# A change to a kernel

A Trainium2 kernel in raw Bass. Each change is traced through the code before it is run; then its result is given, and at the end why.

## The inputs

From the reference program:

~~~python
kernel_name = 'mk_adaln_ffn_d1_seqx_r2_fff9f0'
~~~

The reference program's inputs, by name, type and shape:

~~~text
x: float32 [4, 1024, 512]
cond_256: float32 [4, 128]
L0_cond_q_right: float32 [4, 128]
L0_cond_spectral_gate: float32 [1, 1, 1, 128]
L0_ffn_gate_w: float32 [8, 512]
L0_ffn_fc1_w: float32 [8, 2048, 512]
L0_ffn_fc1_b: float32 [8, 1, 2048]
L0_ffn_fc2_w: float32 [8, 2048, 512]
L0_ffn_fc2_b: float32 [8, 1, 512]
~~~

## The kernel

This version passes the check below. Parts that the changes do not touch are left out, as marked.

~~~python
from contextlib import ExitStack
import concourse.bass as bass
from concourse import mybir
F32 = mybir.dt.float32
F32R = mybir.dt.float32r
I32 = mybir.dt.int32
BF16 = mybir.dt.bfloat16
ACT = mybir.ActivationFunctionType
ALU = mybir.AluOpType
X = mybir.AxisListType.X
ds = bass.ds
P = 128
def program(nc, x, cond, q_right, spectral, gate_w, fc1_w, fc1_b, fc2_w, fc2_b, out):
    B, S, D = x.shape
    E, H, _ = fc1_w.shape
    TOKENS = B * S
    TOPK = 2
    CAP = TOPK * (TOKENS // E)
    Q = D // P
    TJ = TOKENS // P
    HT = H // P
    SLAB = 512
    SB = SLAB // P
    SLABS = CAP // SLAB
    BLOCKS = E * CAP // P
    NS = E * SLABS
    STEPS = SLABS * HT
    AHEAD = 2
    RAW = 2
    HALF = SLAB // 2
    ROT_AT = (4, 6, 9, 11)
    FINISH_AT = (8, 13)
    PRE_AT = (7, 10, 12, 14)
    XC = 4
    CHUNKS = TJ // XC
    XBUF = 4
    LAG = 3
    UNITS = CHUNKS * Q
    JH = TJ // 2
    FIRST = 3 * SLABS
    BLK = 32
    W1_DMAS = P // BLK
    SKIP = 2 * TOKENS
    x_rows = x.rearrange("b s d -> (b s) d")
    x_tiles = x_rows.rearrange("(p j) d -> p j d", j=TJ)
    out_rows = out.rearrange("b s d -> (b s) d")
    out_tiles = out_rows.rearrange("(p j) d -> p j d", j=TJ)
    w1_rows = fc1_w.rearrange("e h d -> (e h) d")
    w2_rows = fc2_w.rearrange("e h d -> (e h) d")
    b2_rows = fc2_b.rearrange("e a d -> (e a) d")
    gates_dram = nc.dram_tensor("gates_dram", [TOKENS * E, 1], F32, kind="Internal").ap()
    ctx = ExitStack()
    with ctx:
        def sb(name, shape, dt=F32, where=ctx):
            return where.enter_context(nc.sbuf_tensor(name, shape, dt))
        def sem(name):
            return ctx.enter_context(nc.semaphore(name))
        ident = sb("ident", [P, P])
        rot = sb("rot", [P, Q, Q])
        b1T = sb("b1T", [P, E * HT])
        gather_row = sb("gather_row", [P, BLOCKS], I32)
# ... lines 62 to 65 left out
        w1_raw = sb("w1_raw", [P, RAW, D])
# ... lines 67 to 104 left out
        before = sb("before", [P, P], where=early)
# ... lines 106 to 134 left out
        yT_hi = sb("yT_hi", [P, 2, Q, SLAB], F32R)
        yT_lo = sb("yT_lo", [P, 2, Q, SLAB], F32R)
        h_hi = sb("h_hi", [P, 2, SLAB], F32R)
        h_lo = sb("h_lo", [P, 2, SLAB], F32R)
        h_full = sb("h_full", [P, SLAB])
        x_blk = sb("x_blk", [P, 2, D])
        y_half = sb("y_half", [P, Q, HALF])
        y_half2 = sb("y_half2", [P, Q, HALF])
        rows = sb("rows", [P, SB, D])
        b2_bc = sb("b2_bc", [P, D])
        gate_now = sb("gate_now", [P, SB])
        gather_now = sb("gather_now", [P, 2, SB], I32)
        scatter_now = sb("scatter_now", [P, 2, SB], I32)
        gate_at_now = sb("gate_at_now", [P, 2, SB], I32)
        b1_next = sb("b1_next", [P, HT])
        b1_now = sb("b1_now", [P, HT])
        eo = ctx.enter_context(nc.psum_tensor("eo", [P, SB, D], F32))
        hp = ctx.enter_context(nc.psum_tensor("hp", [P, 2, SLAB], F32))
        wp = ctx.enter_context(nc.psum_tensor("wp", [P, Q, P], F32))
        xp = ctx.enter_context(nc.psum_tensor("xp", [P, 2, HALF], F32))
# ... lines 155 to 164 left out
        x_in0 = [sem(f"x_in0_{q}") for q in range(Q)]
        x_in = [x_in0] + [[sem(f"x_in{c}")] for c in range(1, CHUNKS)]
        x0_in = [sem(f"x0_in{b}") for b in range(SB)]
        out_init = sem("out_init")
        w1_in = [sem(f"w1_in{c}") for c in range(RAW)]
        w2_in = [sem(f"w2_in{c}") for c in range(RAW)]
        consts_ready, pool_chain, now_ready = sem("consts_ready"), sem("pool_chain"), sem("now_ready")
        small_T, b1_T, b1_kept = sem("small_T"), sem("b1_T"), sem("b1_kept")
        squares_ready, norms_ready, grot_ready = sem("squares_ready"), sem("norms_ready"), sem("grot_ready")
        xT_ps, xT_hi_ready, xT_ready, xT_used = sem("xT_ps"), sem("xT_hi_ready"), sem("xT_ready"), sem("xT_used")
        logitsT_kept, logits_T = sem("logitsT_kept"), sem("logits_T")
        y0_begun, part_ready = sem("y0_begun"), sem("part_ready")
        shifted, exps_ready, counts_ready, ahead_ready = (
            sem("shifted"), sem("exps_ready"), sem("counts_ready"), sem("ahead_ready"))
        gates_ready, gates_stored = sem("gates_ready"), sem("gates_stored")
        hot_t_ready, hots_p_ready = sem("hot_t_ready"), sem("hots_p_ready")
        hots_ready, hots_used, slots_ready = sem("hots_ready"), sem("hots_used"), sem("slots_ready")
        tables_ready, signs_ready = sem("tables_ready"), sem("signs_ready")
        dve_chain = sem("dve_chain")
        w1_T, w1_hi_ready, w1_ready = sem("w1_T"), sem("w1_hi_ready"), sem("w1_ready")
        w2_hi_ready, w2_ready = sem("w2_hi_ready"), sem("w2_ready")
        blk_in = [sem(f"blk_in{c}") for c in range(2)]
        x_T, rotated, y_hi_ready, y_ready = sem("x_T"), sem("rotated"), sem("y_hi_ready"), sem("y_ready")
        fc1_done, fc2_done = sem("fc1_done"), sem("fc2_done")
        h_hi_ready, h_full_ready, h_ready = sem("h_hi_ready"), sem("h_full_ready"), sem("h_ready")
        rows_in, b2_in, rows_out = sem("rows_in"), sem("b2_in"), sem("rows_out")
        pre_done, sums_ready, b1_taken, b1_found = (
            sem("pre_done"), sem("sums_ready"), sem("b1_taken"), sem("b1_found"))
        def experts(eng, body):
            with eng.Fori(0, E - 1) as e:
                body(e, False)
            body(E - 1, True)
        block = ctx.enter_context(nc.Block())
        @block.sync
        def _(sp):
            sp.dma_start(small[0:Q, :], cond).then_inc(small_in, 16)
            sp.dma_start(small[Q:2 * Q, :], q_right).then_inc(small_in, 16)
            sp.dma_start(small[2 * Q:2 * Q + 1, :], spectral.rearrange("a b c d -> (a b c) d")).then_inc(small_in, 16)
            sp.dma_start(gw_nat[:, :], gate_w).then_inc(gw_in, 16)
            for q in range(Q):
                sp.dma_start(x_all[:, 0:XC, q * P:(q + 1) * P], x_tiles[:, 0:XC, q * P:(q + 1) * P]).then_inc(x_in0[q], 16)
            sp.dma_start(b1_nat[:, :], fc1_b.rearrange("e a (t p) -> (e a t) p", p=P)).then_inc(b1_in, 16)
            for c in range(1, CHUNKS):
                tiles = slice(XC * c, XC * (c + 1))
                sp.dma_start(x_all[:, tiles, :], x_tiles[:, tiles, :]).then_inc(x_in[c][0], 16)
            def load_w1(row, c):
                tile = w1_rows[ds(row, P), :].rearrange("(hq r) (k dq c) -> dq r k hq c", r=BLK, k=Q, c=BLK)
                for dq in range(P // BLK):
                    part = w1_raw[dq * BLK:(dq + 1) * BLK, c, :].rearrange("r (k hq c) -> r k hq c", k=Q, c=BLK)
                    sp.dma_start(part, tile[dq]).then_inc(w1_in[c], 16)
            for n in range(RAW):
                load_w1(n * P, n)
                sp.dma_start(w2_raw[:, n, :], w2_rows[n * P:(n + 1) * P, :]).then_inc(w2_in[n], 16)
            for c in range(CHUNKS):
                tiles = slice(XC * c, XC * (c + 1))
                for arrived in x_in[c]:
                    sp.wait_ge(arrived, 16)
                sp.dma_start(out_tiles[:, tiles, :], x_all[:, tiles, :]).then_inc(out_init, 16)
            with sp.Fori(1, E * HT // RAW) as m:
                for c in range(RAW):
                    sp.wait_ge(w1_T, RAW * m + (c - RAW + 1))
                    load_w1(m * (RAW * P) + c * P, c)
                    sp.wait_ge(w2_ready, RAW * m + (c - RAW + 1))
                    sp.dma_start(w2_raw[:, c, :], w2_rows[ds(m * (RAW * P) + c * P, P), :]).then_inc(w2_in[c], 16)
        @block.gpsimd
        def _(pool):
            chain = [0]
            def link(ins):
                chain[0] += 1
                ins.then_inc(pool_chain, 1)
                pool.wait_ge(pool_chain, chain[0])
            link(pool.memset(ident[:, :], 0.0))
            pool.affine_select(out=ident[:, :], in_=ident[:, :], compare_op=ALU.not_equal, fill=1.0, base=0,
                               pattern=[[-1, P]], channel_multiplier=1).then_inc(consts_ready, 1)
            link(pool.memset(sign[:, :, :, :], 1.0))
            NEGATIVE = (((0, 1), (0, 2), (0, 3), (1, 2), (2, 3), (3, 1)), ((1, 0), (1, 2), (2, 0), (2, 3), (3, 0), (3, 1)))
            for a in range(2):
                for i, j in NEGATIVE[a]:
                    ins = pool.memset(sign[:, a, i, j:j + 1], -1.0)
            ins.then_inc(signs_ready, 1)
            pool.iota(part_i[:, :], pattern=[[0, 1]], base=0, channel_multiplier=1)
            pool.iota(j1[:, :], pattern=[[1, TJ]], base=1, channel_multiplier=0, allow_small_or_imprecise_dtypes=True)
            pool.iota(first_i[:, :], pattern=[[-1, E]], base=E, channel_multiplier=0)
            pool.iota(expert_i[:, :], pattern=[[1, E], [0, BLOCKS // E]], base=0, channel_multiplier=0)
            pool.iota(base_i[:, :], pattern=[[CAP, E]], base=0, channel_multiplier=0).then_inc(consts_ready, 1)
            pool.iota(value[:, :, :], pattern=[[1, P], [0, TJ]], base=0, channel_multiplier=0,
                      allow_small_or_imprecise_dtypes=True)
# ... lines 252 to 254 left out
            pool.affine_select(out=before[:, :], in_=ones[:, :], compare_op=ALU.is_gt, fill=0.0, base=0,
                               pattern=[[1, P]], channel_multiplier=-1).then_inc(consts_ready, 1)
            pool.wait_ge(slots_ready, 1)
            for b in range(SB):
                pool.indirect_dma_start(
                    rows[:, b, :], None, x_rows,
                    bass.IndirectOffsetOnAxis(ap=gather_row[:, b:b + 1], axis=0)).then_inc(x0_in[b], 16)
            pool.wait_ge(gates_ready, 1)
            pool.dma_start(gates_dram.rearrange("(p j e) a -> p j (e a)", j=TJ, e=E), gm[:, :, :]).then_inc(gates_stored, 16)
            pool.wait_ge(tables_ready, 1)
            def take_rows(s, par):
                pool.tensor_copy(gather_now[:, par, :], gather_row[:, ds(SB * s, SB)]).then_inc(now_ready, 1)
                pool.tensor_copy(scatter_now[:, par, :], scatter_row[:, ds(SB * s, SB)]).then_inc(now_ready, 1)
                pool.tensor_copy(gate_at_now[:, par, :], gate_row[:, ds(SB * s, SB)]).then_inc(now_ready, 1)
                pool.wait_ge(now_ready, 3 * (s + 1))
                pool.nop(nofuse=True)
            def gather_x(s, par, u, first=False):
                if not first:
                    pool.wait_ge(x_T, 4 * s + 2 * u)
                    pool.nop(nofuse=True)
                for bb in range(2):
                    b = 2 * u + bb
                    pool.indirect_dma_start(
                        x_blk[:, bb, :], None, x_rows,
                        bass.IndirectOffsetOnAxis(ap=gather_now[:, par, b:b + 1], axis=0)).then_inc(blk_in[bb], 16)
            def gather_rows(par):
                for b in range(SB):
                    pool.indirect_dma_start(
                        rows[:, b, :], None, out_rows,
                        bass.IndirectOffsetOnAxis(ap=gather_now[:, par, b:b + 1], axis=0)).then_inc(rows_in, 16)
                    pool.indirect_dma_start(
                        gate_now[:, b:b + 1], None, gates_dram,
                        bass.IndirectOffsetOnAxis(ap=gate_at_now[:, par, b:b + 1], axis=0)).then_inc(rows_in, 16)
            take_rows(0, 0)
            take_rows(1, 1)
            gather_x(1, 1, 0, first=True)
            pool.dma_start(b2_bc[:, :], b2_rows[0:1, :].partition_broadcast(P)).then_inc(b2_in, 16)
            pool.wait_ge(gates_stored, 16)
            pool.wait_ge(out_init, 16 * CHUNKS)
            pool.wait_ge(x_T, SB)
            gather_rows(0)
            gather_x(1, 1, 1)
            def expert(e, last):
                for half in range(SLABS):
                    s = e * SLABS + half
                    end = last and half == SLABS - 1
                    for b in range(SB):
                        pool.wait_ge(sums_ready, SB * (s + 1) + b + 1)
                        pool.nop(nofuse=True)
                        pool.indirect_dma_start(
                            out_rows, bass.IndirectOffsetOnAxis(ap=scatter_now[:, half, b:b + 1], axis=0),
                            rows[:, b, :], None, bounds_check=TOKENS - 1, oob_is_err=False).then_inc(rows_out, 16)
                    pool.wait_ge(rows_out, (s + 1) * (16 * SB))
                    pool.nop(nofuse=True)
                    if not (last and half >= SLABS - 2):
                        take_rows(s + 2, half)
                        gather_x(s + 2, half, 0)
                    if not end:
                        if half == SLABS - 1:
                            pool.dma_start(b2_bc[:, :], b2_rows[ds(e + 1, 1), :].partition_broadcast(P)
                                           ).then_inc(b2_in, 16)
                        gather_rows((half + 1) % 2)
                    if not (last and half >= SLABS - 2):
# ... lines 318 to 320 left out
        def _(act):
            act.wait_ge(squares_ready, 1)
            act.activation(nrm[:, 2:4], nrm[:, 0:2], ACT.Sqrt).then_inc(norms_ready, 1)
            def keep_logits(g):
                act.wait_ge(xT_used, Q * (g + 1))
                if g >= 2:
                    act.wait_ge(logits_T, g - 1)
                act.activation(logitsT[:, g % 2, :], hp[0:2 * E, g % 2, :], ACT.Copy).then_inc(logitsT_kept, 1)
# ... lines 329 to 337 left out
            act.activation(ex[:, :, :], dl[:, :, :], ACT.Exp).then_inc(exps_ready, 1)
            act.wait_ge(consts_ready, 2)
            act.wait_ge(part_ready, 1)
            for c in range(2 * TOPK):
# ... lines 342 to 347 left out
            def make_tile(e, hh, n, c):
                act.wait_ge(w1_T, n + 1)
                act.activation(w1T_hi[:, hh, :, :], w1_turned[:, c, :, :], ACT.Copy).then_inc(w1_hi_ready, 1)
                act.wait_ge(w2_in[c], 16 * e * (HT // RAW) + 16 * (hh // RAW + 1))
                act.activation(w2_hi[:, hh, :], w2_raw[:, c, :], ACT.Copy).then_inc(w2_hi_ready, 1)
            def hidden(g, hh, first=0):
                c = hh % 2
                act.wait_ge(fc1_done, g + 1)
                if first == 0:
                    act.wait_ge(fc2_done, g * SB)
                act.activation(h_hi[:, c, :], hp[:, c, :], ACT.Relu, bias=b1_now[:, hh:hh + 1]).then_inc(h_hi_ready, 1)
                if first < 2:
                    act.wait_ge(h_ready, g + 1)
                act.activation(h_full[:, :], hp[:, c, :], ACT.Relu, bias=b1_now[:, hh:hh + 1]).then_inc(h_full_ready, 1)
            def split_y(s, par, u):
                act.wait_ge(rotated, 8 * s + 4 * u + (4 - 8 + FIRST))
                act.activation(yT_hi[:, par, :, u * HALF:(u + 1) * HALF], y_half[:, :, :], ACT.Copy
                               ).then_inc(y_hi_ready, 1)
            for n in range(AHEAD):
                make_tile(0, n, n, n)
            for u, y in enumerate((y_half, y_half2)):
                act.wait_ge(x_T, 2 * (u + 1))
                for i in range(Q):
                    act.activation(y[:, i, :], eo_half[:, 4 * u, :], ACT.Copy, scale=rot[:, i, 0:1]).then_inc(y0_begun, 1)
            for u, y in enumerate((y_half, y_half2)):
                act.wait_ge(rotated, 3 * (u + 1))
                act.activation(yT_hi[:, 0, :, u * HALF:(u + 1) * HALF], y[:, :, :], ACT.Copy).then_inc(y_hi_ready, 1)
            act.wait_ge(b1_kept, 1)
            act.activation(b1_now[:, :], b1T[:, 0:HT], ACT.Copy).then_inc(b1_taken, 1)
            act.wait_ge(b1_taken, 1)
            hidden(0, 0, first=2)
            def expert(e, last):
                for half in range(SLABS):
                    for hh in range(HT):
# ... lines 382 to 387 left out
                        if not (end and hh == HT - 1):
                            if hh == HT - 1 and half == SLABS - 1:
                                act.wait_ge(b1_found, e + 1)
                                act.wait_ge(h_full_ready, g + 1)
                                act.activation(b1_now[:, :], b1_next[:, :], ACT.Copy).then_inc(b1_taken, 1)
                                act.wait_ge(b1_taken, e + 2)
                            hidden(g + 1, (hh + 1) % HT)
                        if half == SLABS - 1 and hh == HT // 2 and not last:
                            act.activation(b1_next[:, :], b1T[:, ds((e + 1) * HT, HT)], ACT.Copy).then_inc(b1_found, 1)
                        if hh in FINISH_AT and not end:
                            split_y(e * SLABS + half + 1, (half + 1) % 2, FINISH_AT.index(hh))
            experts(act, expert)
        @block.vector
        def _(dve):
            chain = [0]
            def link(ins):
                chain[0] += 1
                ins.then_inc(dve_chain, 1)
                dve.wait_ge(dve_chain, chain[0])
            dve.wait_ge(small_T, 1)
# ... lines 408 to 410 left out
            link(dve.tensor_reduce(nrm[:, 0:2], sq[:, :, :], X, ALU.add))
            dve.tensor_scalar(nrm[:, 0:2], nrm[:, 0:2], 1e-8, None, ALU.add).then_inc(squares_ready, 1)
            dve.wait_ge(norms_ready, 1)
            link(dve.reciprocal(nrm[:, 0:2], nrm[:, 2:4]))
# ... lines 415 to 417 left out
            MOVES = ((0, slice(0, 4), slice(0, 4)), (1, slice(0, 4, 2), slice(1, 4, 2)), (1, slice(1, 4, 2), slice(0, 4, 2)),
# ... lines 419 to 440 left out
            dve.tensor_copy(b1T[:, :], b1_ps).then_inc(b1_kept, 1)
            dve.wait_ge(consts_ready, 2)
            dve.tensor_copy(part_f[:, :], part_i[:, :]).then_inc(part_ready, 1)
            dve.tensor_copy(first_f[:, :], first_i[:, :]).then_inc(h_ready, 1)
            dve.tensor_copy(expert_f[:, :], expert_i[:, :])
            link(dve.tensor_copy(base_f[:, :], base_i[:, :]))
            for u in range(UNITS):
                dve.wait_ge(xT_hi_ready, u + 1)
                dve.tensor_tensor(xT_lo[:, u % XBUF, :], eo[:, u % Q, :], xT_hi[:, u % XBUF, :].bitcast(F32), ALU.subtract
                                  ).then_inc(xT_ready, 1)
            def per_e(ap):
                return ap.unsqueeze(2).to_broadcast([P, TJ, E])
            mx, sm, v1, v2, w1m, w2m, gs, g1, g2 = (st[:, k, :] for k in range(9))
# ... lines 454 to 464 left out
            for k, (v, w) in enumerate(((v1, w1m), (v2, w2m))):
# ... lines 466 to 471 left out
                if k == 0:
                    link(dve.scalar_tensor_tensor(score[:, :, :], hot_k, -2.0, score[:, :, :], ALU.mult, ALU.add))
            dve.wait_ge(consts_ready, 3)
            link(dve.tensor_tensor_scan(cnt[:, :, :].rearrange("p k j -> p (k j)"),
                                        carry[:, :, :].rearrange("p k j -> p (k j)"),
# ... lines 477 to 491 left out
            link(dve.tensor_scalar(b_i[:, :], slot_i[:, :], P - 1, None, ALU.bitwise_and))
            dve.tensor_copy(q_f[:, :, :].rearrange("p k j -> p (k j)"), q_i[:, :]).then_inc(sums_ready, SB)
            link(dve.tensor_copy(b_f[:, :, :].rearrange("p k j -> p (k j)"), b_i[:, :]))
            for c in range(2 * TOPK):
# ... lines 496 to 504 left out
                dve.tensor_tensor(hot_q[:, k, 0, :, js], hot_t[:, c % 2, :, :],
                                  j1[:, js].unsqueeze(1).to_broadcast([P, BLOCKS, JH]), ALU.mult).then_inc(hots_ready, 1)
            link(dve.tensor_tensor(gs, v1, v2, ALU.add))
            link(dve.reciprocal(gs, gs))
# ... lines 509 to 511 left out
            link(dve.tensor_tensor(wt[:, :, :], hot[:, 1, :, :].rearrange("p e j -> p j e"), per_e(g2), ALU.mult))
            dve.tensor_tensor(gm[:, :, :], gm[:, :, :], wt[:, :, :], ALU.add).then_inc(gates_ready, 1)
            dve.wait_ge(hots_used, 2 * TOPK)
            link(dve.tensor_copy(j_part[:, :], token_ps[:, 0, :]))
            link(dve.scalar_tensor_tensor(token1[:, :], token_ps[:, 1, :], float(TJ), j_part[:, :], ALU.mult, ALU.add))
            dve.tensor_scalar(gather_row[:, :], token1[:, :], -1.0, 0.0, ALU.add, ALU.max).then_inc(slots_ready, 1)
            dve.tensor_scalar(gate_f[:, :], token1[:, :], -1.0, 0.0, ALU.add, ALU.max)
            link(dve.tensor_scalar(skip[:, :], token1[:, :], 0.0, float(SKIP), ALU.is_equal, ALU.mult))
# ... lines 520 to 522 left out
            def turn_tile(e, hh, n, c):
                dve.wait_ge(w1_in[c], 16 * W1_DMAS * (e * (HT // RAW) + (hh // RAW + 1)))
                dve.wait_ge(w1_ready, n - 1)
                dve.transpose(w1_turned[:, c, :, :].rearrange("p q n -> p (q n)"), w1_raw[:, c, :]).then_inc(w1_T, 1)
            def make_tile(hh, n, c):
                dve.wait_ge(w1_hi_ready, n + 1)
                dve.tensor_tensor(w1T_lo[:, hh, :, :], w1_turned[:, c, :, :], w1T_hi[:, hh, :, :].bitcast(F32), ALU.subtract
                                  ).then_inc(w1_ready, 1)
                dve.wait_ge(w2_hi_ready, n + 1)
                dve.tensor_tensor(w2_lo[:, hh, :], w2_raw[:, c, :], w2_hi[:, hh, :].bitcast(F32), ALU.subtract
                                  ).then_inc(w2_ready, 1)
            def hidden_low(g, c):
                dve.wait_ge(h_full_ready, g + 1)
                dve.tensor_tensor(h_lo[:, c, :], h_full[:, :], h_hi[:, c, :].bitcast(F32), ALU.subtract
                                  ).then_inc(h_ready, 1)
            def rotate(s, k, jj):
                j = 2 * (k % 2) + jj
                if jj == 0:
                    dve.wait_ge(x_T, 4 * s + k + 1)
                for i in range(Q):
                    if j == 0:
                        if i == 0:
                            dve.wait_ge(y_ready, 2 * s + k // 2)
                        ins = dve.tensor_scalar(y_half[:, i, :], xp[:, jj, :], rot[:, i, j:j + 1], None, ALU.mult)
                    else:
                        if i == 0:
                            dve.wait_ge(rotated, 8 * s + 2 * k + (jj - 8 + FIRST))
                        ins = dve.scalar_tensor_tensor(y_half[:, i, :], xp[:, jj, :], rot[:, i, j:j + 1],
                                                       y_half[:, i, :], ALU.mult, ALU.add)
                ins.then_inc(rotated, 1)
            def split_y(s, par, u, y=y_half):
                dve.wait_ge(y_hi_ready, 2 * s + u + 1)
                dst = slice(u * HALF, (u + 1) * HALF)
                dve.tensor_tensor(yT_lo[:, par, :, dst], y[:, :, :], yT_hi[:, par, :, dst].bitcast(F32),
                                  ALU.subtract).then_inc(y_ready, 1)
            for n in range(AHEAD):
                dve.wait_ge(w1_in[n], 16 * W1_DMAS)
                dve.transpose(w1_turned[:, n, :, :].rearrange("p q n -> p (q n)"), w1_raw[:, n, :]).then_inc(w1_T, 1)
                make_tile(n, n, n)
            def add_component(u, y, j, n):
                if n:
                    dve.wait_ge(rotated, 3 * u + n)
                for i in range(Q):
                    if n == 0:
                        dve.wait_ge(y0_begun, Q * u + i + 1)
                    ins = dve.scalar_tensor_tensor(y[:, i, :], eo_half[:, 4 * u + j, :], rot[:, i, j:j + 1], y[:, i, :],
                                                   ALU.mult, ALU.add)
                ins.then_inc(rotated, 1)
            add_component(0, y_half, 2, 0)
            add_component(0, y_half, 3, 1)
            add_component(0, y_half, 1, 2)
            add_component(1, y_half2, 2, 0)
            split_y(0, 0, 0)
            add_component(1, y_half2, 3, 1)
            add_component(1, y_half2, 1, 2)
            split_y(0, 0, 1, y_half2)
            hidden_low(0, 0)
            def expert(e, last):
                for half in range(SLABS):
                    s = e * SLABS + half
                    end = last and half == SLABS - 1
                    for hh in range(HT):
                        g = e * STEPS + half * HT + hh
                        tile = e * HT + hh + AHEAD
                        if half == 0 and hh + AHEAD < HT:
                            turn_tile(e, hh + AHEAD, tile, hh % RAW)
                            make_tile(hh + AHEAD, tile, hh % RAW)
                        if half == SLABS - 1 and hh + AHEAD >= HT and not last:
                            turn_tile(e + 1, hh + AHEAD - HT, tile, hh % RAW)
                            make_tile(hh + AHEAD - HT, tile, hh % RAW)
                        if not end:
                            for k, at in enumerate(ROT_AT):
                                if hh in (at, at + 1):
                                    rotate(s + 1, k, hh - at)
                            if hh in FINISH_AT:
                                split_y(s + 1, (half + 1) % 2, FINISH_AT.index(hh))
                        if hh in PRE_AT:
                            b = PRE_AT.index(hh)
                            if b == 0:
                                dve.wait_ge(rows_in, (s + 1) * (32 * SB))
                                dve.wait_ge(b2_in, 16 * (e + 1))
                            dve.scalar_tensor_tensor(rows[:, b, :], b2_bc[:, :], gate_now[:, b:b + 1], rows[:, b, :],
                                                     ALU.mult, ALU.add).then_inc(pre_done, 1)
                        if not (end and hh == HT - 1):
                            hidden_low(g + 1, (hh + 1) % 2)
                        if hh == HT - 1:
                            for b in range(SB):
                                dve.wait_ge(fc2_done, (g + 1) * SB + b + 1)
                                dve.wait_ge(pre_done, SB * s + b + 1)
                                dve.scalar_tensor_tensor(rows[:, b, :], eo[:, b, :], gate_now[:, b:b + 1],
                                                         rows[:, b, :], ALU.mult, ALU.add).then_inc(sums_ready, 1)
            experts(dve, expert)
        @block.tensor
        def _(pe):
            pe.wait_ge(consts_ready, 1)
            pe.wait_ge(small_in, 48)
            pe.wait_ge(gw_in, 16)
            pe.transpose(small_ps, small[0:9, :], ident[0:9, 0:9]).then_inc(fc2_done, SB)
            for q in range(Q):
                ins = pe.transpose(gw_ps[:, q * E:(q + 1) * E], gw_nat[:, q * P:(q + 1) * P], ident[0:E, 0:E])
            ins.then_inc(small_T, 1)
            def take_logits(u):
                bank = hp[0:2 * E, (u // Q) % 2, :]
                q = u % Q
                pe.wait_ge(xT_ready, u + 1)
                if q == 0 and u >= 2 * Q:
                    pe.wait_ge(logitsT_kept, u // Q - 1)
                pe.matmul(bank, grot_hl[:, q, :], xT_hi[:, u % XBUF, :], start=(q == 0), stop=False)
                pe.matmul(bank, grot_hl[:, q, :], xT_lo[:, u % XBUF, :], start=False, stop=(q == Q - 1)).then_inc(xT_used, 1)
            def turn_logits(g):
                pe.wait_ge(logitsT_kept, g + 1)
                for t in range(XC):
                    at = (g * XC + t) * 2 * E
                    ins = pe.transpose(xp_all[:, at:at + 2 * E], logitsT[:, g % 2, t * P:(t + 1) * P],
                                       ident[0:2 * E, 0:2 * E])
                ins.then_inc(logits_T, 1)
            for u in range(UNITS + LAG):
                if u < UNITS:
# ... lines 641 to 644 left out
                    for t in range(XC):
                        ins = pe.transpose(eo[:, u % Q, t * P:(t + 1) * P],
                                           x_all[:, (u // Q) * XC + t, (u % Q) * P:(u % Q + 1) * P], ident[:, :])
                    ins.then_inc(xT_ps, 1)
                if u == LAG - 1:
                    pe.wait_ge(b1_in, 16)
                    pe.wait_ge(grot_ready, 1)
                    pe.transpose(b1_ps, b1_nat[:, :], ident[:, :]).then_inc(b1_T, 1)
                if u >= LAG:
                    take_logits(u - LAG)
                if u % Q == 1 and u >= 2 * Q:
                    turn_logits(u // Q - 2)
            turn_logits(CHUNKS - 1)
            pe.wait_ge(consts_ready, 3)
            pe.wait_ge(counts_ready, 1)
            pe.matmul(ahead_ps, before[:, :], tot[:, :], start=True, stop=False)
            pe.matmul(ahead_ps[:, E:2 * E], ones[:, :], tot[:, 0:E], start=False, stop=True).then_inc(ahead_ready, 1)
            def transpose_x(s, k):
                if k % 2 == 0:
                    for bb in range(2):
                        pe.wait_ge(blk_in[bb], 32 * s + 16 * (k // 2) - 16)
                pe.wait_ge(rotated, 8 * s + 2 * k + (FIRST - 8))
                for jj in range(2):
                    for bb in range(2):
                        j = 2 * (k % 2) + jj
                        ins = pe.transpose(xp[:, jj, bb * P:(bb + 1) * P], x_blk[:, bb, j * P:(j + 1) * P], ident[:, :])
                ins.then_inc(x_T, 1)
            def fc1(g, tile, hh, par):
                pe.wait_ge(w1_ready, tile + 1)
                pe.wait_ge(h_ready, g)
                bank = hp[:, hh % 2, :]
                for q in range(Q):
                    pe.matmul(bank, w1T_hi[:, hh, q, :], yT_hi[:, par, q, :], start=(q == 0), stop=False)
                    pe.matmul(bank, w1T_hi[:, hh, q, :], yT_lo[:, par, q, :], start=False, stop=False)
                    ins = pe.matmul(bank, w1T_lo[:, hh, q, :], yT_hi[:, par, q, :], start=False, stop=(q == Q - 1))
                ins.then_inc(fc1_done, 1)
            def fc2(e, g, s, hh, c):
                pe.wait_ge(w2_ready, e * HT + hh + 1)
                pe.wait_ge(h_hi_ready, g + 1)
                for b in range(SB):
                    if hh == 0:
                        pe.wait_ge(sums_ready, SB * s + (b + 1))
                    blk = slice(b * P, (b + 1) * P)
                    pe.matmul(eo[:, b, :], h_hi[:, c, blk], w2_hi[:, hh, :], start=(hh == 0), stop=False)
# ... lines 689 to 694 left out
            for c in range(2 * TOPK):
                pe.wait_ge(hots_ready, c + 1)
                pe.wait_ge(hots_p_ready, c + 1)
                for j in range(c % 2 * JH, (c % 2 + 1) * JH):
                    ins = pe.matmul(token_ps, hot_b[:, c // 2, :, j], hot_q[:, c // 2, :, :, j],
                                    start=(c == 0 and j == 0), stop=(c == 2 * TOPK - 1 and j == TJ - 1))
                ins.then_inc(hots_used, 1)
            for b in range(SB):
                pe.wait_ge(x0_in[b], 16)
                for j in range(Q):
                    ins = pe.transpose(eo_half[:, 4 * (b // 2) + j, b % 2 * P:(b % 2 + 1) * P], rows[:, b, j * P:(j + 1) * P], ident[:, :])
                ins.then_inc(x_T, 1)
            pe.wait_ge(w1_ready, 1)
            for u in range(2):
                pe.wait_ge(y_ready, u + 1)
                cols = slice(u * HALF, (u + 1) * HALF)
                for q in range(Q):
                    pe.matmul(hp[:, 0, cols], w1T_hi[:, 0, q, :], yT_hi[:, 0, q, cols], start=(q == 0), stop=False)
                    pe.matmul(hp[:, 0, cols], w1T_hi[:, 0, q, :], yT_lo[:, 0, q, cols], start=False, stop=False)
                    ins = pe.matmul(hp[:, 0, cols], w1T_lo[:, 0, q, :], yT_hi[:, 0, q, cols], start=False, stop=(q == Q - 1))
            ins.then_inc(fc1_done, 1)
            def expert(e, last):
                for half in range(SLABS):
                    s = e * SLABS + half
                    end = last and half == SLABS - 1
                    for hh in range(HT):
                        g = e * STEPS + half * HT + hh
                        if hh in ROT_AT and not end:
                            transpose_x(s + 1, ROT_AT.index(hh))
                        if hh < HT - 1:
                            fc1(g + 1, e * HT + hh + 1, hh + 1, half)
                        elif not end:
                            pe.wait_ge(y_ready, 2 * (s + 2))
                            fc1(g + 1, e * HT + (HT if half == SLABS - 1 else 0), 0, (half + 1) % 2)
                        fc2(e, g, s, hh, hh % 2)
            experts(pe, expert)
_INS = ['x', 'cond_256', 'L0_cond_q_right', 'L0_cond_spectral_gate', 'L0_ffn_gate_w', 'L0_ffn_fc1_w',
        'L0_ffn_fc1_b', 'L0_ffn_fc2_w', 'L0_ffn_fc2_b']
def kernel(**inputs):
# ... lines 734 to 739 left out
    for name in _INS:
        a = _np.ascontiguousarray(inputs[name])
        arrays[f"in_{name}"] = a
        args.append(nc.dram_tensor(f"in_{name}", a.shape, _mybir.dt.from_np(a.dtype), kind="ExternalInput").ap())
    shape = tuple(inputs["x"].shape)
    args.append(nc.dram_tensor("out_0", shape, _mybir.dt.float32, kind="ExternalOutput").ap())
# ... lines 746 to 749 left out
~~~

## The check

Each version is built for the chip and then run in the instruction-level simulator with its race detector on. The run must end, and the outputs must be finite and agree with the reference within bounds. A version can fail by a data race, a semaphore race, a deadlock, NaN or inf, wrong values, a read of memory that it has not written, or a refusal by the build. The simulator fills memory that was never written with NaN and refuses most reads of bytes that still belong to an earlier tile.

## Change 1, to the kernel above

~~~diff
--- before.py
+++ after.py
@@ -28,7 +28,10 @@
     AHEAD = 2
     RAW = 2
     HALF = SLAB // 2
-    ROT_AT = (4, 6, 9, 11)
+    STORE_AT = (1, 5)
+    CUT_AT = (2, 6)
+    TURN_AT = (3, 8)
+    ROT_AT = (4, 9)
     FINISH_AT = (8, 13)
     PRE_AT = (7, 10, 12, 14)
     XC = 4
@@ -48,6 +51,7 @@
     w1_rows = fc1_w.rearrange("e h d -> (e h) d")
     w2_rows = fc2_w.rearrange("e h d -> (e h) d")
     b2_rows = fc2_b.rearrange("e a d -> (e a) d")
+    slots_dram = nc.dram_tensor("slots_dram", [2, 2, P, D], F32, kind="Internal").ap()
     gates_dram = nc.dram_tensor("gates_dram", [TOKENS * E, 1], F32, kind="Internal").ap()
     ctx = ExitStack()
     with ctx:
@@ -138,8 +142,10 @@
         h_lo = sb("h_lo", [P, 2, SLAB], F32R)
         h_full = sb("h_full", [P, SLAB])
         x_blk = sb("x_blk", [P, 2, D])
+        x_cut = sb("x_cut", [P, 2, D])
+        x_turned = sb("x_turned", [P, 2, Q, P])
         y_half = sb("y_half", [P, Q, HALF])
-        y_half2 = sb("y_half2", [P, Q, HALF])
+        y_half2 = x_turned[:, :, :, :].rearrange("p b q n -> p (b q n)").rearrange("p (q n) -> p q n", q=Q)
         rows = sb("rows", [P, SB, D])
         b2_bc = sb("b2_bc", [P, D])
         gate_now = sb("gate_now", [P, SB])
@@ -168,7 +174,8 @@
         out_init = sem("out_init")
         w1_in = [sem(f"w1_in{c}") for c in range(RAW)]
         w2_in = [sem(f"w2_in{c}") for c in range(RAW)]
-        consts_ready, pool_chain, now_ready = sem("consts_ready"), sem("pool_chain"), sem("now_ready")
+        consts_ready, pool_chain = sem("consts_ready"), sem("pool_chain")
+        gather_taken, now_ready = sem("gather_taken"), sem("now_ready")
         small_T, b1_T, b1_kept = sem("small_T"), sem("b1_T"), sem("b1_kept")
         squares_ready, norms_ready, grot_ready = sem("squares_ready"), sem("norms_ready"), sem("grot_ready")
         xT_ps, xT_hi_ready, xT_ready, xT_used = sem("xT_ps"), sem("xT_hi_ready"), sem("xT_ready"), sem("xT_used")
@@ -184,6 +191,7 @@
         w1_T, w1_hi_ready, w1_ready = sem("w1_T"), sem("w1_hi_ready"), sem("w1_ready")
         w2_hi_ready, w2_ready = sem("w2_hi_ready"), sem("w2_ready")
         blk_in = [sem(f"blk_in{c}") for c in range(2)]
+        cut_out, cut_in, cut_T, cut_turned = sem("cut_out"), sem("cut_in"), sem("cut_T"), sem("cut_turned")
         x_T, rotated, y_hi_ready, y_ready = sem("x_T"), sem("rotated"), sem("y_hi_ready"), sem("y_ready")
         fc1_done, fc2_done = sem("fc1_done"), sem("fc2_done")
         h_hi_ready, h_full_ready, h_ready = sem("h_hi_ready"), sem("h_full_ready"), sem("h_ready")
@@ -194,6 +202,11 @@
             with eng.Fori(0, E - 1) as e:
                 body(e, False)
             body(E - 1, True)
+        def load_cut(eng, to, rows_128, arrived):
+            cut = rows_128.rearrange("(hq r) (k dq c) -> dq r k hq c", r=BLK, k=Q, c=BLK)
+            for dq in range(W1_DMAS):
+                part = to[dq * BLK:(dq + 1) * BLK, :].rearrange("r (k hq c) -> r k hq c", k=Q, c=BLK)
+                eng.dma_start(part, cut[dq]).then_inc(arrived, 16)
         block = ctx.enter_context(nc.Block())
         @block.sync
         def _(sp):
@@ -208,10 +221,7 @@
                 tiles = slice(XC * c, XC * (c + 1))
                 sp.dma_start(x_all[:, tiles, :], x_tiles[:, tiles, :]).then_inc(x_in[c][0], 16)
             def load_w1(row, c):
-                tile = w1_rows[ds(row, P), :].rearrange("(hq r) (k dq c) -> dq r k hq c", r=BLK, k=Q, c=BLK)
-                for dq in range(P // BLK):
-                    part = w1_raw[dq * BLK:(dq + 1) * BLK, c, :].rearrange("r (k hq c) -> r k hq c", k=Q, c=BLK)
-                    sp.dma_start(part, tile[dq]).then_inc(w1_in[c], 16)
+                load_cut(sp, w1_raw[:, c, :], w1_rows[ds(row, P), :], w1_in[c])
             for n in range(RAW):
                 load_w1(n * P, n)
                 sp.dma_start(w2_raw[:, n, :], w2_rows[n * P:(n + 1) * P, :]).then_inc(w2_in[n], 16)
@@ -262,15 +272,18 @@
             pool.wait_ge(gates_ready, 1)
             pool.dma_start(gates_dram.rearrange("(p j e) a -> p j (e a)", j=TJ, e=E), gm[:, :, :]).then_inc(gates_stored, 16)
             pool.wait_ge(tables_ready, 1)
-            def take_rows(s, par):
-                pool.tensor_copy(gather_now[:, par, :], gather_row[:, ds(SB * s, SB)]).then_inc(now_ready, 1)
+            def take_gather(s, par):
+                pool.tensor_copy(gather_now[:, par, :], gather_row[:, ds(SB * s, SB)]).then_inc(gather_taken, 1)
+                pool.wait_ge(gather_taken, s + 1)
+                pool.nop(nofuse=True)
+            def take_scatter(s, par):
                 pool.tensor_copy(scatter_now[:, par, :], scatter_row[:, ds(SB * s, SB)]).then_inc(now_ready, 1)
                 pool.tensor_copy(gate_at_now[:, par, :], gate_row[:, ds(SB * s, SB)]).then_inc(now_ready, 1)
-                pool.wait_ge(now_ready, 3 * (s + 1))
+                pool.wait_ge(now_ready, 2 * (s + 1))
                 pool.nop(nofuse=True)
             def gather_x(s, par, u, first=False):
                 if not first:
-                    pool.wait_ge(x_T, 4 * s + 2 * u)
+                    pool.wait_ge(cut_out, 16 * (2 * s + u - 2))
                     pool.nop(nofuse=True)
                 for bb in range(2):
                     b = 2 * u + bb
@@ -285,8 +298,9 @@
                     pool.indirect_dma_start(
                         gate_now[:, b:b + 1], None, gates_dram,
                         bass.IndirectOffsetOnAxis(ap=gate_at_now[:, par, b:b + 1], axis=0)).then_inc(rows_in, 16)
-            take_rows(0, 0)
-            take_rows(1, 1)
+            for s in range(2):
+                take_gather(s, s)
+                take_scatter(s, s)
             gather_x(1, 1, 0, first=True)
             pool.dma_start(b2_bc[:, :], b2_rows[0:1, :].partition_broadcast(P)).then_inc(b2_in, 16)
             pool.wait_ge(gates_stored, 16)
@@ -298,6 +312,9 @@
                 for half in range(SLABS):
                     s = e * SLABS + half
                     end = last and half == SLABS - 1
+                    if not (last and half >= SLABS - 2):
+                        take_gather(s + 2, half)
+                        gather_x(s + 2, half, 0)
                     for b in range(SB):
                         pool.wait_ge(sums_ready, SB * (s + 1) + b + 1)
                         pool.nop(nofuse=True)
@@ -307,8 +324,7 @@
                     pool.wait_ge(rows_out, (s + 1) * (16 * SB))
                     pool.nop(nofuse=True)
                     if not (last and half >= SLABS - 2):
-                        take_rows(s + 2, half)
-                        gather_x(s + 2, half, 0)
+                        take_scatter(s + 2, half)
                     if not end:
                         if half == SLABS - 1:
                             pool.dma_start(b2_bc[:, :], b2_rows[ds(e + 1, 1), :].partition_broadcast(P)
@@ -394,8 +410,21 @@
                             hidden(g + 1, (hh + 1) % HT)
                         if half == SLABS - 1 and hh == HT // 2 and not last:
                             act.activation(b1_next[:, :], b1T[:, ds((e + 1) * HT, HT)], ACT.Copy).then_inc(b1_found, 1)
-                        if hh in FINISH_AT and not end:
-                            split_y(e * SLABS + half + 1, (half + 1) % 2, FINISH_AT.index(hh))
+                        if not end:
+                            s1 = e * SLABS + half + 1
+                            if hh in STORE_AT:
+                                u = STORE_AT.index(hh)
+                                for bb in range(2):
+                                    act.wait_ge(blk_in[bb], 16 * (2 * s1 + u - 1))
+                                act.dma_start(slots_dram[u].rearrange("b p d -> p b d"), x_blk[:, :, :]).then_inc(cut_out, 16)
+                            if hh in CUT_AT:
+                                u = CUT_AT.index(hh)
+                                act.wait_ge(cut_out, 16 * (2 * s1 + u - 1))
+                                act.wait_ge(cut_T, 2 * s1 + u - 1)
+                                for bb in range(2):
+                                    load_cut(act, x_cut[:, bb, :], slots_dram[u, bb], cut_in)
+                            if hh in FINISH_AT:
+                                split_y(s1, (half + 1) % 2, FINISH_AT.index(hh))
             experts(act, expert)
         @block.vector
         def _(dve):
@@ -535,20 +564,25 @@
                 dve.wait_ge(h_full_ready, g + 1)
                 dve.tensor_tensor(h_lo[:, c, :], h_full[:, :], h_hi[:, c, :].bitcast(F32), ALU.subtract
                                   ).then_inc(h_ready, 1)
-            def rotate(s, k, jj):
-                j = 2 * (k % 2) + jj
-                if jj == 0:
-                    dve.wait_ge(x_T, 4 * s + k + 1)
+            def turn_x(s, u):
+                dve.wait_ge(cut_in, 2 * W1_DMAS * 16 * (2 * s + u - 1))
+                dve.wait_ge(rotated, 8 * s + 4 * u + (FIRST - 8))
+                for bb in range(2):
+                    dve.transpose(x_turned[:, bb, :, :].rearrange("p q n -> p (q n)"), x_cut[:, bb, :]
+                                  ).then_inc(cut_turned if bb == 0 else cut_T, 1)
+            def rotate(s, u, j):
+                if j == 0:
+                    dve.wait_ge(cut_T, 2 * s + u)
+                    dve.wait_ge(cut_turned, 2 * s + u - 1)
+                    dve.wait_ge(y_ready, 2 * s + u)
+                else:
+                    dve.wait_ge(rotated, 8 * s + 4 * u + (j - 8 + FIRST))
                 for i in range(Q):
+                    y = y_half[:, i, :].rearrange("p (b n) -> p b n", b=2)
                     if j == 0:
-                        if i == 0:
-                            dve.wait_ge(y_ready, 2 * s + k // 2)
-                        ins = dve.tensor_scalar(y_half[:, i, :], xp[:, jj, :], rot[:, i, j:j + 1], None, ALU.mult)
+                        ins = dve.tensor_scalar(y, x_turned[:, :, j, :], rot[:, i, j:j + 1], None, ALU.mult)
                     else:
-                        if i == 0:
-                            dve.wait_ge(rotated, 8 * s + 2 * k + (jj - 8 + FIRST))
-                        ins = dve.scalar_tensor_tensor(y_half[:, i, :], xp[:, jj, :], rot[:, i, j:j + 1],
-                                                       y_half[:, i, :], ALU.mult, ALU.add)
+                        ins = dve.scalar_tensor_tensor(y, x_turned[:, :, j, :], rot[:, i, j:j + 1], y, ALU.mult, ALU.add)
                 ins.then_inc(rotated, 1)
             def split_y(s, par, u, y=y_half):
                 dve.wait_ge(y_hi_ready, 2 * s + u + 1)
@@ -568,6 +602,7 @@
                     ins = dve.scalar_tensor_tensor(y[:, i, :], eo_half[:, 4 * u + j, :], rot[:, i, j:j + 1], y[:, i, :],
                                                    ALU.mult, ALU.add)
                 ins.then_inc(rotated, 1)
+            dve.nop().then_inc(cut_T, 1)
             add_component(0, y_half, 2, 0)
             add_component(0, y_half, 3, 1)
             add_component(0, y_half, 1, 2)
@@ -591,11 +626,15 @@
                             turn_tile(e + 1, hh + AHEAD - HT, tile, hh % RAW)
                             make_tile(hh + AHEAD - HT, tile, hh % RAW)
                         if not end:
-                            for k, at in enumerate(ROT_AT):
-                                if hh in (at, at + 1):
-                                    rotate(s + 1, k, hh - at)
-                            if hh in FINISH_AT:
-                                split_y(s + 1, (half + 1) % 2, FINISH_AT.index(hh))
+                            for u in range(2):
+                                if hh == TURN_AT[u] and u == 0:
+                                    turn_x(s + 1, u)
+                                if ROT_AT[u] <= hh < ROT_AT[u] + Q:
+                                    rotate(s + 1, u, hh - ROT_AT[u])
+                                if hh == FINISH_AT[u]:
+                                    split_y(s + 1, (half + 1) % 2, u)
+                                if hh == TURN_AT[u] and u == 1:
+                                    turn_x(s + 1, u)
                         if hh in PRE_AT:
                             b = PRE_AT.index(hh)
                             if b == 0:
@@ -659,16 +698,6 @@
             pe.wait_ge(counts_ready, 1)
             pe.matmul(ahead_ps, before[:, :], tot[:, :], start=True, stop=False)
             pe.matmul(ahead_ps[:, E:2 * E], ones[:, :], tot[:, 0:E], start=False, stop=True).then_inc(ahead_ready, 1)
-            def transpose_x(s, k):
-                if k % 2 == 0:
-                    for bb in range(2):
-                        pe.wait_ge(blk_in[bb], 32 * s + 16 * (k // 2) - 16)
-                pe.wait_ge(rotated, 8 * s + 2 * k + (FIRST - 8))
-                for jj in range(2):
-                    for bb in range(2):
-                        j = 2 * (k % 2) + jj
-                        ins = pe.transpose(xp[:, jj, bb * P:(bb + 1) * P], x_blk[:, bb, j * P:(j + 1) * P], ident[:, :])
-                ins.then_inc(x_T, 1)
             def fc1(g, tile, hh, par):
                 pe.wait_ge(w1_ready, tile + 1)
                 pe.wait_ge(h_ready, g)
@@ -719,8 +748,6 @@
                     end = last and half == SLABS - 1
                     for hh in range(HT):
                         g = e * STEPS + half * HT + hh
-                        if hh in ROT_AT and not end:
-                            transpose_x(s + 1, ROT_AT.index(hh))
                         if hh < HT - 1:
                             fc1(g + 1, e * HT + hh + 1, hh + 1, half)
                         elif not end:
~~~

### Trace

1. Hunks in order.
   - `ROT_AT` changes; `STORE_AT`, `CUT_AT`, `TURN_AT` are new.
   - DRAM `slots_dram` [2,2,P,D] is new.
   - SBUF `x_cut` and `x_turned` are new; `y_half2` becomes a view of `x_turned`.
   - Semaphores `gather_taken`, `cut_out`, `cut_in`, `cut_T`, `cut_turned` are new.
   - `load_cut` is factored out, and `load_w1` calls it.
   - Pool: `take_rows` is split into `take_gather` and `take_scatter`; `gather_x` waits on `cut_out`; `take_gather` and the first `gather_x` move to the head of a step.
   - Activation queue: a store and a cut reload are added.
   - Vector: `turn_x`, a new `rotate`, and a nop that increments `cut_T`.
   - Tensor: `transpose_x` is removed.

2. Shapes. `NEGATIVE` and the slices of `MOVES` give Q = 4, so D = 512. `PRE_AT` reaches 14 and HT is a multiple of RAW, so HT >= 16. A full-square transpose of `b1_nat` suggests E*HT = 128, hence E = 8 with HT = 16. The `half` parities fit SLABS = 2, so FIRST = 6, CAP = 1024, BLOCKS = 64.

3. Layout of the turned data. `load_cut` puts X[32hq+r, 128k+32dq+c] at partition 32dq+r, column 128k+32hq+c. The Trainium skill's VectorE page gives a transpose in independent 32x32 blocks, so `x_turned[p, bb, k, n]` = X[n, 128k+p]. The old `xp[:, jj, bb*P+n]` held the same value. `x_turned[:, :, j, :]` is [P,2,P] and `y` is `(b n)`, so shapes agree. All operands are fp32 SBUF.

4. Counts of `rotated`. The prologue leaves 6. `turn_x(1,0)` waits 8+0-2 = 6; `rotate(1,0,1)` waits 7; the fourth gives 10. `turn_x(1,1)` waits 10, and the `split_y` of Activation waits 10, then 14. In a middle step, s = 5, u = 1, `turn_x` waits 42; the total is then 6+8*4+4 = 42. At s = 15, u = 1 it waits 122, and 6+112+4 = 122. These match.

5. Counts of the cut path. The nop gives `cut_T` = 1. Cut (1,0) waits `cut_T` 1 and `cut_out` 16; eight DMAs give `cut_in` 128, which is `2 * W1_DMAS * 16 * 1`. The turn gives `cut_turned` 1 and `cut_T` 2, and `rotate(1,0,0)` waits 2 and 1. Cut (1,1) waits `cut_T` 2. Cut (2,0) waits 3, after `turn_x(1,1)`. No two reload groups are in flight together, so no partial count passes early.

6. Does a store overwrite a slot still being reloaded? Store (2,0) writes slot 0, whose reload (1,0) finished before cut (1,1) could pass `cut_T` 2. Store (2,1) comes at hh 5, after cut (2,0) waited for `cut_T` 3. Both are ordered.

7. Can the new waits form a cycle? The pool's `gather_x(1,1,1)` waits `cut_out` 16, from Activation at hh 1, whose store waits `blk_in` 16, already issued. `gather_x(2,0,0)` waits 32, from hh 5, whose `blk_in` 32 comes from the gather just named. Cut (1,0) at hh 2 precedes the turn at hh 3, and cut (1,1) at hh 6 needs that turn and its own store at hh 5. In the final half the path is skipped on all engines. No cycle appears.

8. `y_half2` aliases `x_turned`. The first `fc1` needs `y_ready` 2, the last read of `y_half2`. Vector then waits `h_full_ready` before hh 3, so the overwrite is ordered. `y_half` is guarded by `y_ready` 2s+u.

9. Among the removed waits are PE's on `blk_in` and `rotated`. `xp` has no later use in the loop, and `x_blk` is guarded by `cut_out`. The pool's wait on `x_T` for SB is met by the four prologue increments.

10. Is `gather_now` still safe? Before, `take_rows` followed `rows_out`, hence `rows_in`. Now, at s = 0, `gather_rows(0)` issues gathers with offsets `gather_now[:, 0, ...]`; next come `gather_x(1,1,1)` behind `cut_out` 16 and `take_gather(2, 0)`, which rewrites `gather_now[:, 0, :]`. No line waits for `rows_in` in between, and Activation at hh 1 does not imply it. The Trainium skill's GPSIMD page says consecutive Pool instructions are no barrier between Q7 cores, while descriptors come from a pair of cores. This stays open as a possible race, depending on when the offsets are read.

11. SBUF. The growth is `x_cut` 4096 plus `x_turned` 4096 minus the old `y_half2` 4096 = 4096 bytes per partition. How much room was there? The late tensors before the change:
    - `yT_hi`, `yT_lo`: 2*16384 = 32768
    - `h_hi`, `h_lo`: 8192; `h_full`: 2048
    - `x_blk`, `y_half`, `y_half2`: 12288
    - `rows`: 8192; `b2_bc`: 2048

    Sum 65536.

12. The weight tiles are declared in lines left out, but their indexing shows sizes. `w1T_hi[:, hh, :, :]` is 16*4*128*4 = 32768, and so are `w1T_lo`, `w2_hi` and `w2_lo`, taking the low parts as the 4-byte type of their partners in the matmuls: 131072. They are live through the expert loop, so they cannot share bytes with the late tensors. `w1_raw`, `w2_raw` and `w1_turned` take 4096 each: 12288. Running total 208896.

13. Small tensors: `ident` 512, `b1T` 512, `rot` 64, three tables of 256 = 768, `b1_next` and `b1_now` 128, `gate_now` 16, the three `*_now` index tiles 96. Sum 2096, total 210992 before the change. The Trainium skill's SBUF page gives 224 KiB active less 16 KiB of descriptor scratch, about 208 KiB = 212992. The old kernel fits with 2000 bytes left. The new one needs 215088, which is 2096 too many. Even without the small tensors the sum reaches about 208 KiB, and `ident` comes on top.

14. Ranking. The overflow is met at allocation, before anything runs, and is the same on every schedule; it rests on unseen declarations only for the weight tiles. The unordered rewrite of `gather_now` would come later, and is only possible. The forecast is a refusal by the build for lack of SBUF.

Verdict before the run: the build refuses it (chance of passing: 21 in 100).

### Result

The version was refused by the build.

~~~text
AssertionError: ran out of SBUF while allocating tensor rows (dt.float32[128, 4, 512]); need 8192B, have 7200B (base=222144, top=229344)
  line 773, in kernel: program(nc, *args)
  line 149, in program: rows = sb("rows", [P, SB, D])
  line 59, in sb: return where.enter_context(nc.sbuf_tensor(name, shape, dt))
~~~

## Trying a fix

Steps 11 to 13 found it: `x_cut` adds 4096 bytes. The message stops at `rows`, needing 8192 with 7200 left between 222144 and 229344; `b2_bc` and the small tiles follow. `x_blk` can hold the cut after its store, if the next gather waits for both turns. Step 10's open rewrite is ordered too.

~~~diff
--- before.py
+++ after.py
@@ -143,5 +143,5 @@
         h_full = sb("h_full", [P, SLAB])
         x_blk = sb("x_blk", [P, 2, D])
-        x_cut = sb("x_cut", [P, 2, D])
+        x_cut = x_blk
         x_turned = sb("x_turned", [P, 2, Q, P])
         y_half = sb("y_half", [P, Q, HALF])
@@ -284,5 +284,6 @@
             def gather_x(s, par, u, first=False):
                 if not first:
-                    pool.wait_ge(cut_out, 16 * (2 * s + u - 2))
+                    pool.wait_ge(cut_turned, 2 * s + u - 2)
+                    pool.wait_ge(cut_T, 2 * s + u - 1)
                     pool.nop(nofuse=True)
                 for bb in range(2):
@@ -314,4 +315,6 @@
                     end = last and half == SLABS - 1
                     if not (last and half >= SLABS - 2):
+                        pool.wait_ge(rows_in, (s + 1) * (32 * SB))
+                        pool.nop(nofuse=True)
                         take_gather(s + 2, half)
                         gather_x(s + 2, half, 0)
~~~

`rows` now starts near 218048 and the tensors after it end near 228544, below 229344. Gather (1,1) waits for `cut_turned` 1 and `cut_T` 2, from hh 3, before its store at hh 5; gather (2,0) waits for 2 and 3, from hh 8. The `rows_in` wait covers gathers already issued, so no cycle appears. What remains is a race or a build limit in the new cut path that the refusal hid. Chance of passing: 75 in 100.

The patched version passed the check.

The run confirms that the aliased buffer fits and that the waits satisfy the check, in the simulator only, not on a chip. The patch cures the shortage. It gives up the overlap of the next `x_blk` gather with the cut reload and turn, which the separate `x_cut` allowed. Activation's wait on `cut_T` before the reload is now implied by the gather's waits, except at reload (1,0): its gather has `first=True` and waits for neither semaphore, and the nop on Vector meets that wait. The `rows_in` wait was never tested alone, so its need is not proven.

## Why change 1 failed

The rule is that all tensors live together must fit in each partition; it comes from the allocator, which places them before any program exists. The passing kernel was protected by the small room left after its last tensor, and by keeping the gathered rows in `x_blk` alone. Sharing that buffer needs an order in both directions: the store must have read the rows before the reload lands, and both transposes must have read the cut before the next gather writes.

On a chip. The build refuses this version, so no program exists and nothing reaches a chip.

The trace in hindsight. Steps 11 to 13 decided it. False in step 13: "The old kernel fits with 2000 bytes left"; the message and the printed declarations imply about 816 (229344 - 228528, padding aside). Also false there: "2096 too many"; the shortfall is about 3280, and allocation already stops 992 short. The totals 210992 and 215088 are too low for the same reason. The count likely missed tensors in left-out lines. False in step 14: that the overflow rests on unseen declarations "only for the weight tiles"; step 13 also counted tables whose declarations are left out, `scatter_row` and `gate_row`. Step 12 inferred the weight tiles from their indexing and guessed the type of the low parts; step 2 inferred E, HT and SLABS.

Step 10 named a second hazard: `gather_now` rewritten with no wait for `rows_in`. The runs do not settle it, because no version with the early `take_gather` ran without that wait. The patched version orders it: `pool.wait_ge(rows_in, (s + 1) * (32 * SB))` stands before `take_gather`, 128 at s = 0, matching eight DMAs of 16.

To carry over. When a change adds a staging buffer to a kernel whose SBUF is nearly full, add up the tensors live at the same time in bytes per partition, crediting any that become views, and compare the growth with the room left.
